# A change to a kernel

A Trainium2 kernel in Tile. Each change is traced through the code before it is run; then its result is given, and at the end why.

## The inputs

From the reference program:

~~~python
kernel_name = 'mk_metaformer_d2_conv_nhwc96_c05b38'
~~~

The reference program's inputs, by name, type and shape:

~~~text
x: float32 [8, 128, 128, 96]
L0_conv_w1: float32 [192, 96]
L0_conv_soa1_scale: float32 [1]
L0_conv_soa1_bias: float32 [1]
L0_conv_cw0: float32 [16, 9, 192, 2]
L0_conv_cw1: float32 [8, 4, 192, 2]
L0_conv_cw2: float32 [24, 13, 192, 2]
L0_conv_sp_w: float32 [48, 96]
L0_conv_bn_gamma: float32 [48]
L0_conv_bn_beta: float32 [48]
L0_conv_bn_mean: float32 [48]
L0_conv_bn_var: float32 [48]
L0_conv_fc1: float32 [36, 144]
L0_conv_mlp_scale: float32 [1]
L0_conv_mlp_bias: float32 [1]
L0_conv_fc2: float32 [576, 36]
L0_conv_w2: float32 [96, 192]
L0_ffn_W1: float32 [384, 96]
L0_ffn_b1: float32 [384]
L0_ffn_W2: float32 [96, 384]
L0_ffn_b2: float32 [96]
L1_conv_w1: float32 [192, 96]
L1_conv_soa1_scale: float32 [1]
L1_conv_soa1_bias: float32 [1]
L1_conv_cw0: float32 [16, 9, 192, 2]
L1_conv_cw1: float32 [8, 4, 192, 2]
L1_conv_cw2: float32 [24, 13, 192, 2]
L1_conv_sp_w: float32 [48, 96]
L1_conv_bn_gamma: float32 [48]
L1_conv_bn_beta: float32 [48]
L1_conv_bn_mean: float32 [48]
L1_conv_bn_var: float32 [48]
L1_conv_fc1: float32 [36, 144]
L1_conv_mlp_scale: float32 [1]
L1_conv_mlp_bias: float32 [1]
L1_conv_fc2: float32 [576, 36]
L1_conv_w2: float32 [96, 192]
L1_ffn_W1: float32 [384, 96]
L1_ffn_b1: float32 [384]
L1_ffn_W2: float32 [96, 384]
L1_ffn_b2: float32 [96]
~~~

## The kernel

This version passes the check below.

~~~python
from contextlib import ExitStack
import numpy as np
import concourse.bass as bass
import concourse.tile as tile
from concourse import mybir
from concourse._compat import with_exitstack
from concourse.masks import make_identity
F32 = mybir.dt.float32
F16 = mybir.dt.float16
F8 = mybir.dt.float8e5
AF = mybir.ActivationFunctionType
ALU = mybir.AluOpType
AX = mybir.AxisListType
PSUM = bass.MemoryType.PSUM
DRAM = bass.MemoryType.DRAM
B, H, W, C = 8, 128, 128, 96
M = 2 * C
NS = 3
SC = 48
RHID = 36
HID = 4 * C
NKW = W // 2 + 1
HH = H // 2
SCALES = ((16, 9), (8, 4), (24, 13))
NHS = sum(h for h, _ in SCALES)
NWS = sum(w for _, w in SCALES)
NG = 2 * NHS
GP = 112
RG = 8
RH = RG // 2
NRG = H // RG
KC = 4
NKC = NKW // KC
PACK = NKC // 2
GK = 68
UM = 48
UN = 8
NU = NG // UN
NA, NY = 3, 3
LAG = 3
UAHEAD, UPAUSE, UEND = 3, 18, 36
EVENTS_AFTER = ("P", 9)
WE = M + SC
NORM_ACT, NORM_ACT_TAIL = (4, 5, 6, 7), (1, 3, 4, 5, 6, 7)
CAST_ACT, CAST_ACT_TAIL = (0, 1, 2), (0,)
SD_POOL_RAMP = ((0, 1),)
TICK = (
    ("P", 0, 3), ("F", 7, 1), ("S", 6, 0), ("P", 3, 1), ("S", 22, -2), ("S", 2, 1),
    ("S", 23, -2), ("P", 1, 2), ("F", 8, 1), ("S", 3, 1), ("S", 7, 0), ("F", 12, 0),
    ("F", 13, 0), ("S", 8, 0), ("S", 16, -1), ("P", 4, 1), ("P", 12, -1), ("P", 13, -1),
    ("F", 0, 2), ("S", 17, -1), ("F", 14, 0), ("N", 0, 0), ("P", 5, 0), ("S", 9, 0),
    ("F", 9, 1), ("N", 1, 0), ("S", 18, -1), ("F", 15, 0), ("P", 14, -1), ("S", 19, -1),
    ("F", 10, 1), ("S", 0, 3), ("P", 15, -1), ("N", 2, 0), ("P", 16, -1), ("S", 10, 0),
    ("F", 16, 0), ("P", 6, 0), ("S", 11, 0), ("P", 17, -1), ("P", 7, 0), ("S", 12, 0),
    ("S", 4, 1), ("F", 11, 1), ("P", 18, -1), ("P", 8, 0), ("P", 19, -1), ("P", 2, 2),
    ("F", 17, 0), ("P", 20, -1), ("S", 20, -1), ("S", 5, 1), ("F", 18, 0), ("S", 13, 0),
    ("F", 1, 2), ("P", 9, 0), ("S", 21, -1), ("P", 10, 0), ("S", 1, 2), ("F", 2, 2),
    ("F", 3, 2), ("P", 11, 0), ("S", 14, 0), ("S", 15, 0), ("F", 4, 2), ("F", 5, 2),
    ("F", 6, 2),
)
GATE = {
    1: ((19, 0), (30, 1), (41, 2), (50, 3), (55, 4), (58, 5), (63, 6)),
    2: ((3, 7), (19, 8), (27, 9), (35, 10)),
}
RISE = (
    ("F", 12, 0), ("P", 5, 0), ("P", 13, -1), ("U", 0, 0), ("U", 1, 0), ("F", 13, 0),
    ("P", 1, 2), ("P", 14, -1), ("F", 8, 1), ("P", 6, 0), ("F", 9, 1), ("P", 15, -1),
    ("U", 2, 0), ("P", 16, -1), ("P", 17, -1), ("P", 18, -1), ("F", 14, 0), ("P", 19, -1),
    ("F", 10, 1), ("P", 7, 0), ("P", 20, -1), ("F", 0, 3), ("P", 8, 0), ("F", 15, 0),
    ("N", 0, 0), ("N", 1, 0), ("P", 0, 4), ("P", 9, 0), ("F", 1, 2), ("P", 10, 0),
    ("P", 11, 0), ("N", 2, 0), ("F", 16, 0), ("F", 2, 2), ("F", 17, 0), ("F", 3, 2),
    ("P", 12, 0), ("F", 4, 2), ("F", 11, 1), ("F", 5, 2), ("P", 2, 2), ("F", 6, 2),
    ("P", 3, 2), ("F", 7, 2), ("P", 4, 2), ("F", 18, 0),
)
RISE_GATE = {
    1: ((7, 0), (19, 1), (19, 2), (21, 3), (21, 4), (37, 5), (43, 6)),
    2: ((15, 7), (23, 8), (23, 9), (26, 10)),
}
FALL = (
    ("F", 7, 1), ("F", 0, 2), ("S", 6, 0), ("S", 0, 2), ("F", 18, -1), ("S", 1, 1),
    ("S", 7, 0), ("S", 15, -1), ("S", 16, -1), ("S", 8, 0), ("F", 8, 1), ("S", 23, -3),
    ("S", 9, 0), ("S", 2, 1), ("S", 3, 1), ("N", 0, 0), ("S", 20, -2), ("S", 21, -2),
    ("S", 10, 0), ("F", 12, 0), ("F", 1, 2), ("F", 13, 0), ("F", 9, 1), ("F", 10, 1),
    ("S", 17, -1), ("N", 1, 0), ("S", 11, 0), ("S", 12, 0), ("S", 13, 0), ("F", 14, 0),
    ("F", 2, 2), ("S", 18, -1), ("N", 2, 0), ("F", 3, 2), ("F", 15, 0), ("F", 16, 0),
    ("S", 4, 1), ("S", 5, 1), ("F", 4, 2), ("F", 5, 2), ("S", 22, -2), ("F", 17, 0),
    ("F", 6, 2), ("S", 19, -1), ("F", 11, 1), ("S", 14, 0),
)
RAMP = (
    ("P", 0, 4), ("U", 0, 0), ("U", 1, 0), ("P", 3, 2), ("P", 20, -1), ("P", 1, 4),
    ("P", 7, 1), ("P", 13, 0), ("P", 4, 2), ("U", 2, 0), ("N", 1, -1), ("N", 0, 0),
    ("P", 8, 1), ("P", 14, 0), ("N", 2, -1), ("P", 2, 3), ("P", 9, 1), ("P", 10, 1),
    ("P", 15, 0), ("P", 16, 0), ("P", 11, 1), ("P", 5, 2), ("P", 17, 0), ("P", 18, 0),
    ("P", 19, 0), ("P", 12, 1), ("P", 6, 2),
)
TAIL = (
    ("S", 16, -2), ("N", 1, -1), ("S", 9, -1), ("S", 21, -3), ("S", 17, -2), ("S", 1, 1),
    ("N", 2, -1), ("S", 10, -1), ("S", 4, 0), ("S", 22, -3), ("S", 5, 0), ("S", 11, -1),
    ("S", 18, -2), ("S", 19, -2), ("S", 2, 1), ("S", 3, 1), ("S", 12, -1), ("S", 13, -1),
    ("S", 6, 0), ("S", 20, -2), ("N", 0, 0), ("S", 7, 0), ("S", 14, -1), ("S", 23, -3),
    ("S", 8, 0), ("S", 15, -1), ("S", 0, 3),
)
RAMP_BANKS = {
    "pa0": 0, "pa1": 2, "pw0": 1, "pw1": 2, "pt_a": 1, "ps_u": 2, "ps_v0": 3, "ps_v1": 4,
}
BANKS = {
    "ps_g": 4, "ph": 3, "pl": 4, "pa0": 1, "pa1": 0, "pw0": 0, "pw1": 0, "pt_a": 0,
    "pf0": 1, "pf1": 0, "py0": 2, "py1": 2, "pz0": 3, "pz1": 4, "pi0": 3, "pi1": 4,
    "ps_r0": 3, "ps_r1": 4, "pt_c": 1, "pm0": 2, "pm1": 2, "pm2": 0, "po": 1, "px": 3,
    "pg": 3,
}
RISE_BANKS = {
    "ps_g": 3, "ph": 4, "pl": 3, "pa0": 2, "pa1": 0, "pw0": 0, "pw1": 2, "pt_a": 2, "pf0": 0, "pf1": 2, "py0": 1, "py1": 1, "pz0": 3, "pz1": 4, "pi0": 3, "pi1": 4, "px": 3, "pg": 4, "ps_u": 2, "ps_v0": 3, "ps_v1": 4,
}
FALL_BANKS = {
    "pf0": 0, "pf1": 2, "py0": 1, "py1": 1, "pz0": 3, "pz1": 4, "pi0": 4, "pi1": 3,
    "ps_r0": 3, "ps_r1": 4, "pt_c": 0, "pm0": 1, "pm1": 2, "pm2": 2, "po": 0, "px": 4,
}
TAIL_BANKS = {
    "ps_r0": 3, "ps_r1": 4, "pt_c": 1, "pm0": 1, "pm1": 2, "pm2": 2, "po": 0,
}
LAYER_INS = (
    "conv_w1", "conv_soa1_scale", "conv_soa1_bias", "cw", "conv_sp_w", "conv_bn_gamma",
    "conv_bn_beta", "conv_bn_mean", "conv_bn_var", "conv_fc1", "conv_mlp_scale",
    "conv_mlp_bias", "conv_fc2", "conv_w2", "ffn_W1", "ffn_b1", "ffn_W2", "ffn_b2",
)
def _cubic(t, a=-0.75):
    t = abs(t)
    if t <= 1.0:
        return (a + 2) * t**3 - (a + 3) * t**2 + 1.0
    if t < 2.0:
        return a * t**3 - 5 * a * t**2 + 8 * a * t - 4 * a
    return 0.0
def _resize_mat(old, new):
    m = np.zeros((new, old), np.float32)
    for j in range(new):
        s = j * (old - 1) / (new - 1)
        f = int(np.floor(s))
        for k in range(-1, 3):
            m[j, min(max(f + k, 0), old - 1)] += _cubic(s - (f + k))
    return m
def _constants():
    n = np.arange(128)
    ang = 2 * np.pi * ((n[:, None] * n[None, :]) % 128) / 128
    cos, sin = np.cos(ang), np.sin(ang)
    even, odd = np.arange(0, 65, 2), np.arange(1, 64, 2)
    bins = ((1, even), (-1, even[1:-1]), (1, odd), (-1, odd))
    f_w = np.concatenate([cos[:64, b] if c > 0 else -sin[:64, b] for c, b in bins], 1) / 128
    f_w = np.concatenate([f_w, f_w], 0)
    fwd, inv = [], []
    for p in range(2):
        c, s = cos[:HH, p::2], sin[:HH, p::2]
        fwd.append(np.block([[c, -s], [s, c]]))
        inv.append(np.block([[c.T, s.T], [-s.T, c.T]]))
    fwd0, inv0 = np.zeros((2, HH, 2, 2, 2, HH // 2)), np.zeros((2, 2, HH // 2, 2, 2, HH))
    for p in range(2):
        c, s = cos[:HH, p:HH:2].copy(), -sin[:HH, p:HH:2]
        two = np.full((1, HH // 2), 2.0)
        if p == 0:
            s[:, 0] = cos[:HH, HH]
            two[0, 0] = 1.0
        for b in range(2):
            fwd0[b, :, p, 0, b], fwd0[b, :, p, 1, b] = c, s
            inv0[0, b, :, p, b], inv0[1, b, :, p, b] = (c * two).T, (s * two).T
    fwd0, inv0 = fwd0.reshape(128, 2, 128), inv0.reshape(128, 2, 128)
    d = np.concatenate([cos[b] if c > 0 else -sin[b] for c, b in bins], 0) * 2 / 128
    d[0] /= 2
    d[32] /= 2
    d = d[:, :HH]
    rh = np.concatenate([_resize_mat(h, H) for h, _ in SCALES], 1).T
    rh0 = np.zeros((GP, 2, 2, HH // 2))
    for p in range(2):
        f = np.arange(p, HH, 2)
        rh0[:NHS, 0, p] = (rh[:, f] + rh[:, -f % 128]) / 2
        rh0[64:, 1, p] = (rh[:, f] - rh[:, -f % 128]) / 2
    rh0[:NHS, 1, 0, 0] = rh[:, HH]
    rh = np.concatenate([rh[:, 0::2], rh[:, 1::2]], 1)
    rh2 = np.zeros((GP, 128))
    rh2[:NHS] = rh
    rh2[64:] = rh
    rw = np.concatenate([_resize_mat(w, NKW) for _, w in SCALES], 1).T
    rw = np.concatenate([rw[:, odd], rw[:, even]], 1)
    rw4 = np.zeros((128, NKW))
    for i in range(M // UM):
        rw4[32 * i : 32 * i + NWS] = rw
    made = dict(
        dft=f_w, fwd=np.stack(fwd, 1), inv=np.stack(inv, 1), idft=d, rh=rh2, rw=rw4,
        fwd0=fwd0, inv0=inv0, rh0=rh0.reshape(GP, 128),
    )
    return {k: np.ascontiguousarray(v, dtype=np.float32) for k, v in made.items()}
def _bc(ap, n):
    p, a = ap.shape
    return ap.unsqueeze(2).to_broadcast([p, a, n])
def _bc_mid(ap, n):
    p, a = ap.shape
    return ap.unsqueeze(1).to_broadcast([p, n, a])
@with_exitstack
def metaformer_kernel(ctx: ExitStack, tc: tile.TileContext, x, cst, layers, out):
    nc = tc.nc
    mm = nc.tensor.matmul
    dram = ctx.enter_context(tc.tile_pool(name="dram", bufs=1, space=DRAM))
    const = ctx.enter_context(tc.tile_pool(name="const", bufs=1))
    pp = ctx.enter_context(tc.tile_pool(name="psum", bufs=1, space=PSUM))
    banks = dict(BANKS, ps_w=3)
    on_act, on_pool = {}, {}
    def bank2(name):
        return pp.tile([128, 2, 512], F32, name=name, tag=f"d{banks[name]}")
    def bank1(name):
        return pp.tile([128, 512], F32, name=name, tag=f"s{banks[name]}")
    nc.scalar.preload_act_table_set("natural_log_exp_and_others")
    ident = const.tile([128, 128], F32, name="ident")
    make_identity(nc, ident)
    ident8 = const.tile([128, 128], F8, name="ident8")
    nc.vector.tensor_copy(ident8, ident, saturate=False)
    kt = {}
    def constants(*names):
        for k in names:
            kt[k] = const.tile(list(cst[k].shape), F32, name=f"k_{k}")
            nc.sync.dma_start(kt[k], cst[k])
    ones = const.tile([128, 1], F32, name="ones")
    nc.vector.memset(ones, 1.0)
    mid = [dram.tile([W, H, C], F32, name=f"mid{b}") for b in range(B)]
    u_d = [dram.tile([NKW, GP, M], F32, name=f"u_d{l}") for l in range(len(layers))]
    a_d = [dram.tile([128, HH, 2, M], F32, name=f"a_d{i}") for i in range(NA)]
    y_d = [dram.tile([128, HH, 2, C], F32, name=f"y_d{i}") for i in range(NY)]
    def load_filters(l, p):
        cws[l] = us.tile([128, UM, NG], F32, name="cw")
        for i in range(M // UM):
            nc.sync.dma_start(cws[l][32 * i : 32 * i + NWS], p["cw"][:, i * UM : (i + 1) * UM, :])
    def filters(i):
        l, n0 = i // NU, i % NU * UN
        pu = bank2("ps_u")
        pss = [pu[:NKW, i, : UN * UM] for i in range(2)]
        pss += [bank1(f"ps_v{i}")[:NKW, : UN * UM] for i in range(2)]
        for i in range(M // UM):
            mm(
                pss[i].rearrange("p (n m) -> p n m", m=UM),
                kt["rw"][32 * i : 32 * i + NWS],
                cws[l][32 * i : 32 * i + NWS, :, n0 : n0 + UN].rearrange("p m n -> p n m"),
                start=True,
                stop=True,
            )
        yield
        u = us.tile([NKW, UN, M], F32, name="u", bufs=3)
        uv = u.rearrange("p n (i m) -> p i n m", m=UM)
        for i, ps in enumerate(pss):
            o = ps.rearrange("p (n m) -> p n m", m=UM)
            if i < 2:
                nc.scalar.copy(uv[:, i], o)
            else:
                nc.vector.tensor_copy(uv[:, i], o)
            if i == 1:
                yield
        n1 = n0 if n0 < NHS else 64 + n0 - NHS
        nc.sync.dma_start(u_d[l][:, n1 : n1 + UN, :], u)
        yield
    def padding(l):
        dst = u_d[l][:, NHS:64, :].rearrange("k (a n) m -> k a (n m)", n=4)
        nc.sync.dma_start(dst, _bc_mid(pad, 4))
    K1 = C + 1
    temps = [{}, {}]
    def load(l, name, shape, view):
        temps[l][name] = us.tile(shape, F32, name=name)
        nc.sync.dma_start(temps[l][name], view)
        return temps[l][name]
    def kept(l, name, shape, dtype=F32):
        wts[l][name] = const.tile(shape, dtype, name=f"{name}_{l}")
        return wts[l][name]
    def row(v, n):
        return v.partition_broadcast(n)
    def projection_weights(l, p):
        bva = load(l, "bva", [K1, SC], row(p["conv_bn_var"], K1))
        gam = load(l, "gam", [K1, SC], row(p["conv_bn_gamma"], K1))
        yield
        spw = load(l, "spw", [C, SC], p["conv_sp_w"])
        raw = us.tile([C, WE], F32, name="raw")
        nc.sync.dma_start(raw[:, :M], p["conv_w1"])
        yield
        bmu = load(l, "bmu", [K1, SC], row(p["conv_bn_mean"], K1))
        bet = load(l, "bet", [K1, SC], row(p["conv_bn_beta"], K1))
        yield
        soa_s = load(l, "soa_s", [128, 1], row(p["conv_soa1_scale"], 128))
        if l == 0:
            constants("dft")
        yield
        bns = us.tile([K1, SC], F32, name="bns")
        t0 = us.tile([K1, SC], F32, name="bn_t0")
        nc.vector.tensor_scalar(bva, bva, 1e-5, None, ALU.add)
        nc.scalar.activation(t0, bva, AF.Ln)
        nc.scalar.activation(bns, t0, AF.Exp, scale=-0.5)
        nc.vector.tensor_tensor(t0, bns, bns, ALU.mult)
        nc.vector.tensor_tensor(t0, t0, bva, ALU.mult)
        nc.vector.tensor_scalar(t0, t0, -0.5, 1.5, ALU.mult, ALU.add)
        nc.vector.tensor_tensor(bns, bns, t0, ALU.mult)
        nc.vector.tensor_tensor(bns, bns, gam, ALU.mult)
        nc.vector.tensor_tensor(raw[:, M:], spw, bns[:C], ALU.mult)
        cen = us.tile([C, C], F32, name="cen")
        nc.vector.tensor_scalar(cen, ident[:C, :C], -1.0 / C, None, ALU.add)
        temps[l]["cen"] = cen
        if l:
            yield
        ps = bank1("ps_w")
        mm(ps[:C, :WE], cen, raw, start=True, stop=True)
        w1 = kept(l, "w1", [K1, WE])
        nc.scalar.copy(w1[:C], ps[:C, :WE])
        nc.vector.memset(w1[C:], 0.0)
        nc.vector.tensor_tensor(t0, bmu, bns, ALU.mult)
        nc.vector.tensor_tensor(w1[C:, M:], bet[C:], t0[C:], ALU.subtract)
        nc.vector.tensor_scalar(kept(l, "dft", [128, 128]), kt["dft"], soa_s, None, ALU.mult)
        yield
    def other_weights(l, p):
        wt = wts[l]
        fc1g = load(l, "fc1g", [C, RHID], p["conv_fc1"][:C, :])
        fc1s = us.tile([2 * SC, RHID], F32, name="fc1s")
        nc.sync.dma_start(fc1s[:SC], p["conv_fc1"][C:, :])
        yield
        nc.sync.dma_start(fc1s[SC:], p["conv_fc1"][C:, :])
        nc.sync.dma_start(kept(l, "mlp_s", [GK, 1]), row(p["conv_mlp_scale"], GK))
        nc.vector.memset(kept(l, "fc1g", [C, GK]), 0.0)
        nc.vector.memset(kept(l, "fc1s", [2 * SC, GK]), 0.0)
        yield
        nc.sync.dma_start(kept(l, "mlp_b", [GK, 1]), row(p["conv_mlp_bias"], GK))
        dc = kept(l, "dc", [HH, 1])
        nc.sync.dma_start(dc, row(p["conv_soa1_bias"], HH))
        nc.vector.memset(kept(l, "fc2", [GK, NS * M]), 0.0)
        yield
        nc.sync.dma_start(wt["fc2"][:RHID], p["conv_fc2"])
        nc.sync.dma_start(kept(l, "w2a", [128, C]), p["conv_w2"][:128, :])
        yield
        nc.sync.dma_start(kept(l, "w2c", [128, C]), p["conv_w2"][64:, :])
        w2b = kept(l, "w2b", [128, C])
        nc.sync.dma_start(w2b[:64], p["conv_w2"][128:, :])
        yield
        nc.sync.dma_start(w2b[64:], p["conv_w2"][:64, :])
        ps = bank1("ps_w")
        mm(ps[:C, :RHID], temps[l]["cen"], fc1g, start=True, stop=True)
        nc.scalar.mul(wt["fc1g"][:, :RHID], ps[:C, :RHID], 1.0 / (H * W))
        nc.scalar.mul(wt["fc1s"][:, :RHID], fc1s, 1.0 / (H * W))
        nc.vector.tensor_scalar(dc, dc, 2.0, None, ALU.mult)
        yield
    def token_weights(l, p):
        wt = wts[l]
        f1 = load(l, "f1_f", [C, HID], p["ffn_W1"])
        yield
        f2 = load(
            l, "f2_f", [128, HID // 128, C], p["ffn_W2"].rearrange("(k p) c -> p k c", p=128)
        )
        yield
        b1 = load(l, "b1_f", [128, HID // 128], p["ffn_b1"].rearrange("(k p) -> p k", p=128))
        b2 = load(l, "b2_f", [128, C], p["ffn_b2"].partition_broadcast(128))
        yield
        yield
        for name, t in (("f1", f1), ("f2", f2), ("b1", b1), ("b2", b2)):
            nc.vector.tensor_copy(kept(l, f"{name}_q", list(t.shape), F8), t, saturate=False)
        nc.vector.tensor_copy(kept(l, "b1", [128, HID // 128]), wt["b1_q"])
        nc.vector.tensor_copy(kept(l, "b2", [128, C], F16), wt["b2_q"])
        yield
    def background():
        load_filters(0, layers[0])
        constants("rw")
        yield
        yield from other_weights(0, layers[0])
        for k in ("fwd", "rh", "inv", "rh0", "fwd0", "inv0", "idft"):
            constants(k)
            yield
        padding(0)
        yield
        load_filters(1, layers[1])
        yield
        yield from token_weights(0, layers[0])
        yield from projection_weights(1, layers[1])
        yield from other_weights(1, layers[1])
        yield from token_weights(1, layers[1])
    wts, cws = [{} for _ in layers], [None for _ in layers]
    xTs = [const.tile([C + 1, RG, 128], F32, name=f"xT{i}") for i in range(2)]
    for t in xTs:
        nc.vector.memset(t[C:], 1.0)
    rwT = const.tile([C, 2, 128], F32, name="rwT")
    nc.vector.memset(rwT, 0.0)
    eps = const.tile([128, 2, RG], F32, name="eps")
    for i, e in enumerate((1e-6, 1e-5)):
        nc.vector.memset(eps[:, i], e)
    ab = ctx.enter_context(tc.tile_pool(name="ab", bufs=2))
    early = ExitStack()
    us = early.enter_context(tc.tile_pool(name="us", bufs=1))
    pad = us.tile([NKW, 4 * M], F32, name="pad")
    nc.gpsimd.memset(pad, 0.0)
    def rows(ap, g, s):
        v = ap.rearrange("(a w) (s h) c -> w a s h c", a=2, s=2)
        return v[:, :, s, g * RH : (g + 1) * RH, :]
    def pixel_rows(ap, g, p, a):
        v = ap.rearrange("(a w) (s h) c -> w a s (h c)", a=2, s=2)
        h = g * RH + 2 * p
        return v[:, a, :, h * C : (h + 2) * C]
    class Norms:
        def __init__(self):
            self.st, self.slots = None, []
        def stats(self, slot, xt):
            if self.st is None:
                self.st = ab.tile([128, 2, RG, 6], F32, name="st")
            for j in range(RG):
                nc.vector.bn_stats(self.st[:, slot, j, :], xt[:, j, :])
            self.slots.append(slot)
            return self
        def steps(self):
            if not self.slots:
                yield from [None] * 3
                return
            sl = slice(min(self.slots), max(self.slots) + 1)
            def new(name):
                return ab.tile([128, 2, RG], F32, name=f"n_{name}")
            add, mult = ALU.add, ALU.mult
            tt, stt = nc.vector.tensor_tensor, nc.vector.scalar_tensor_tensor
            me, mo = self.st[:, sl, :, 1], self.st[:, sl, :, 4]
            d, v, a, rs, nb = (new(i) for i in ("d", "v", "a", "rs", "nb"))
            sm = ab.tile([128, 2, RG, 2], F32, name="n_sm")
            self.sm, self.a, self.rs, self.nb = sm, a, rs, nb
            d, v, a, rs, sm = (i[:, sl] for i in (d, v, a, rs, sm))
            tt(sm, self.st[:, sl, :, 1:3], self.st[:, sl, :, 4:6], add)
            tt(d, me, mo, ALU.subtract)
            stt(v, d, 0.25, d, mult, mult)
            stt(v, sm[:, :, :, 1], 1.0 / C, v, mult, add)
            tt(v, v, eps[:, sl], add)
            yield
            nc.scalar.activation(rs, v, AF.Ln)
            nc.scalar.activation(rs, rs, AF.Exp, scale=-0.5)
            yield
            stt(a, rs, -0.5, rs, mult, mult)
            tt(a, a, v, mult)
            stt(rs, a, 1.5, rs, add, mult)
            if 1 in self.slots:
                nb = self.nb[:, 1]
                stt(nb, self.sm[:, 1, :, 0], -0.5, self.rs[:, 1], mult, mult)
            yield
    class Job:
        def __init__(self, l, b):
            self.l, self.b, self.wt = l, b, wts[l]
            self.n = l * B + b
            self.src = x[b] if l == 0 else mid[b]
            self.dst = out[b] if l == len(layers) - 1 else mid[b]
            self.a, self.y = a_d[self.n % NA], y_d[self.n % NY]
    def pixels(jb, g):
        wt = jb.wt
        xt = ab.tile([128, 2, 2, 2 * C], F32, name="xt", bufs=3)
        for p in range(2):
            for a in range(2):
                nc.sync.dma_start(xt[64 * p : 64 * p + 64, a], pixel_rows(jb.src, g, p, a))
        yield
        if g == 0:
            jb.gs = ab.tile([C, NRG], F32, name="gs")
            jb.acc = ab.tile([128, 4, SC], F32, name="acc")
        xt = xt.rearrange("p a s (j c) -> p (a s j) c", c=C)
        nm = norms[-1].stats(0, xt)
        yield
        rs = nm.rs[:, 0]
        xn = ab.tile([128, RG, C], F32, name="xn_a")
        nc.gpsimd.tensor_tensor(xn, xt, _bc(rs, C), ALU.mult)
        yield
        pt = bank2("pt_a").rearrange("p a (r t) -> p (a r) t", t=128)[:C]
        for j in range(RG):
            nc.tensor.transpose(pt[:, j, :], xn[:, j, :], ident)
        yield
        xT = xTs[g % 2]
        nc.scalar.activation(xT[:C], pt, AF.Copy, accum_out=jb.gs[:, g : g + 1])
        yield
        sds = []
        for j in range(2):
            pw = bank2(f"pw{j}")[:, :, : 2 * WE]
            for a in range(2):
                for i in range(2):
                    o = pw[:, a, i * WE : (i + 1) * WE]
                    mm(o, xT[:, 4 * a + 2 * i + j, :], wt["w1"], start=True, stop=True)
            yield
            r = ab.tile([128, 2, 2, WE], F32, name="r")
            nc.scalar.activation(r.rearrange("p a s c -> p a (s c)"), pw, AF.Relu)
            yield
            xs = ab.tile([128, 2, 2, M], F32, name="xs")
            nc.scalar.activation(xs, r[:, :, :, :M], AF.Square)
            yield
            rc = r[:, :, :, M:].rearrange("p a s c -> p (a s) c")
            if g == 0 and j == 0:
                nc.gpsimd.tensor_copy(jb.acc, rc)
            else:
                nc.gpsimd.tensor_tensor(jb.acc, jb.acc, rc, ALU.add)
            yield
            sd = ab.tile([128, 2, 2, M], F32, name="sd")
            for e, op in enumerate((ALU.add, ALU.subtract)):
                on = nc.gpsimd if (j, e) in on_pool["sd"] else nc.vector
                on.tensor_tensor(sd[:, e], xs[:, 0], xs[:, 1], op)
            sds.append(sd)
            yield
        pas = []
        for j, sd in enumerate(sds):
            pa = bank2(f"pa{j}")[:, :, : 2 * M]
            for p in range(2):
                for e in range(2):
                    mm(
                        pa[64 * e : 64 * e + 64, p].rearrange("q (s m) -> q s m", m=M),
                        wt["dft"][64 * p : 64 * p + 64, 64 * e : 64 * e + 64],
                        sd[64 * p : 64 * p + 64, e],
                        start=True,
                        stop=True,
                    )
            pas.append(pa.rearrange("q p (s m) -> q p s m", m=M))
            yield
        at = ab.tile([128, RH, 2, M], F32, name="at")
        av = at.rearrange("q (p j) e m -> q p j e m", j=2)
        for j, pa in enumerate(pas):
            lo = ab.tile([128, 2, M], F32, name="lo")
            nc.scalar.copy(lo, pa[:, :, 1, :])
            yield
            nc.vector.tensor_tensor(av[:, :, j, 0, :], pa[:, :, 0, :], lo, ALU.add)
            nc.vector.tensor_tensor(av[:, :, j, 1, :], pa[:, :, 0, :], lo, ALU.subtract)
            if j == 0:
                yield
        nc.sync.dma_start(jb.a[:, g * RH : (g + 1) * RH], at)
        yield
    def gate(jb):
        wt = jb.wt
        gsum = ab.tile([C, 1], F32, name="gsum", bufs=1)
        nc.vector.tensor_reduce(gsum, jb.gs, AX.X, ALU.add)
        sacc = ab.tile([128, 2, SC], F32, name="sacc", bufs=1)
        nc.vector.tensor_tensor(sacc, jb.acc[:, :2], jb.acc[:, 2:], ALU.add)
        yield
        ps = bank1("ps_g")[: 2 * SC, 0:1]
        mm(ps, sacc.rearrange("p r s -> p (r s)"), ones, start=True, stop=True)
        yield
        ssum = ab.tile([2 * SC, 1], F32, name="ssum", bufs=1)
        nc.vector.tensor_copy(ssum, ps)
        yield
        ph = bank1("ph")[:GK, 0:1]
        mm(ph, wt["fc1g"], gsum, start=True, stop=False)
        mm(ph, wt["fc1s"], ssum, start=False, stop=True)
        yield
        hr = ab.tile([GK, 1], F32, name="hr", bufs=1)
        hm = ab.tile([GK, 1], F32, name="hm", bufs=1)
        nc.vector.tensor_scalar(hr, ph, 0.0, None, ALU.max)
        nc.vector.scalar_tensor_tensor(hm, hr, wt["mlp_s"], hr, ALU.mult, ALU.mult)
        nc.vector.tensor_tensor(hm, hm, wt["mlp_b"], ALU.add)
        yield
        pl = bank1("pl")[:C, : 2 * NS]
        for u in range(2):
            for s in range(NS):
                at = s * M + u * C
                mm(
                    pl[:, u * NS + s : u * NS + s + 1], wt["fc2"][:, at : at + C], hm,
                    start=True, stop=True,
                )
        yield
        lv = pl.rearrange("p (u s) -> p u s", s=NS)
        mx = ab.tile([C, 2], F32, name="mx", bufs=1)
        lg = ab.tile([C, 2, NS], F32, name="lg", bufs=1)
        nc.vector.tensor_reduce(mx, lv, AX.X, ALU.max)
        nc.vector.tensor_tensor(lg, lv, _bc(mx, NS), ALU.subtract)
        yield
        nc.scalar.activation(lg, lg, AF.Exp)
        yield
        den = mx
        nc.vector.tensor_reduce(den, lg, AX.X, ALU.add)
        nc.vector.reciprocal(den, den)
        h0 = 0
        for s, (h, _) in enumerate(SCALES):
            to = rwT.rearrange("p u (r h) -> p u r h", r=2)[:, :, :, h0 : h0 + h]
            r, d = (
                v.unsqueeze(2).unsqueeze(3).to_broadcast([C, 2, 2, h]) for v in (lg[:, :, s], den)
            )
            nc.vector.tensor_tensor(to, r, d, ALU.mult)
            h0 += h
        yield
        pg = bank1("pg")[:GP, :M]
        for u in range(2):
            nc.tensor.transpose(pg[:, u * C : (u + 1) * C], rwT[:, u, :GP], ident[:C, :C])
        yield
        rw = ab.tile([GP, M], F32, name="rw")
        nc.scalar.copy(rw, pg)
        jb.rw = rw
        yield
    def chunk(k):
        p0, c = (64, k) if k < PACK else (0, k - PACK)
        return k * KC, p0 + c * KC
    def frequencies(jb, k):
        wt = jb.wt
        k0, re = chunk(k)
        im, packed = re + 32, k == PACK
        n = KC + packed
        al = ab.tile([128, 2, KC, M], F32, name="al")
        ut = ab.tile([GP, KC + 1, M], F32, name="ut")
        av = jb.a.rearrange("k h e m -> h e k m")
        for p, first in enumerate((re, im)):
            for e in range(2):
                nc.sync.dma_start(al[64 * p : 64 * p + 64, e], av[:, e, first : first + KC])
        ud = u_d[jb.l].rearrange("k n m -> n k m")
        nc.sync.dma_start(ut[:, 1:], ud[:, k0 : k0 + KC])
        if packed:
            nc.sync.dma_start(ut[:, :1], ud[:, NKW - 1 :])
        yield
        nc.gpsimd.tensor_tensor(ut[:, -n:], ut[:, -n:], _bc_mid(jb.rw, n), ALU.mult)
        if packed:
            nc.vector.tensor_scalar(al[:HH, 0, 0, :], al[:HH, 0, 0, :], wt["dc"], None, ALU.add)
        yield
        alf = al.rearrange("p e k m -> p e (k m)")
        utf = ut.rearrange("p k m -> p (k m)")
        def filter_mm(j):
            pf = bank2(f"pf{j // 2}")
            for t in range(1 if packed and j == 0 else 0, 3):
                c0 = (j + 1) * M + 128 * t
                for i in range(2):
                    mm(
                        pf[:, i, t * 128 : (t + 1) * 128],
                        utf[64 * i : 64 * i + NHS, c0 : c0 + 128],
                        kt["rh"][64 * i : 64 * i + NHS, :],
                        start=True,
                        stop=True,
                    )
            return pf
        def filter_mm_packed():
            px = bank1("px").rearrange("p (t f) -> p t f", t=2)
            for t in range(2):
                pv = px[:, t, :256].rearrange("p (i b k) -> p i b k", b=2, k=HH // 2)
                for b in range(2):
                    c0 = (1 - b) * M + 128 * t
                    mm(
                        pv[:, :, b, :], utf[:, c0 : c0 + 128],
                        kt["rh0"].rearrange("p (i k) -> p i k", k=HH // 2),
                        start=True, stop=True,
                    )
            return px
        def fft_mm(j):
            py = bank2(f"py{j // 2}").rearrange("p a (b e k) -> p (a b) e k", e=2, k=128)
            pack = packed and j == 0
            for t in (0, 2, 1) if pack else range(3):
                c0 = j * M + 128 * t
                for e in range(2):
                    fe, f0 = kt["fwd"][:, e, :], kt["fwd0"][:, e, :]
                    parts = [(0, 128, f0 if pack and t == 0 else fe)]
                    if pack and t == 1:
                        parts = [(0, 64, f0), (64, 128, fe)]
                    for p0, p1, f in parts:
                        mm(py[p0:p1, t, e, :], alf[:, e, c0 + p0 : c0 + p1], f, start=True, stop=True)
            return py.rearrange("p t e (r k) -> p (t e) r k", k=HH)[:, :6]
        def filter_out(pf, px=None):
            cf = ab.tile([128, 2, 3, 128], F32, name="cf")
            pv = pf[:, :, : 3 * 128].rearrange("p r (t f) -> p r t f", f=128)
            if px is None:
                nc.scalar.copy(cf, pv)
                return cf
            xv = px[:, :, :256].rearrange("p t (r f) -> p r t f", f=128)
            nc.scalar.copy(cf[:, :, 0, :], xv[:, :, 0])
            nc.scalar.copy(cf[:64, :, 1, :], xv[:64, :, 1])
            nc.scalar.copy(cf[64:, :, 1, :], pv[64:, :, 1, :])
            nc.scalar.copy(cf[:, :, 2, :], pv[:, :, 2, :])
            return cf
        def products(yv, cf, pack):
            pr = ab.tile([128, 2, 6, 2, HH], F32, name="pr")
            cr, ci = (
                cf[:, i].rearrange("p t f -> p (t f)").rearrange("p (t k) -> p t k", k=HH)
                for i in range(2)
            )
            p0, p1 = pr[:, 0], pr[:, 1]
            crb = cr.unsqueeze(2).to_broadcast([128, 6, 2, HH])
            nc.vector.tensor_tensor(p0, yv, crb, ALU.mult)
            nc.vector.scalar_tensor_tensor(
                p1[:, :, 0, :], yv[:, :, 1, :], -1.0, ci, ALU.mult, ALU.mult
            )
            nc.vector.tensor_tensor(p1[:, :, 1, :], yv[:, :, 0, :], ci, ALU.mult)
            if pack:
                for q, te in ((slice(0, 64), slice(0, 3, 2)), (slice(64, 128), slice(0, 1))):
                    nc.vector.tensor_tensor(
                        p0[q, te, 1, :: HH // 2], yv[q, te, 1, :: HH // 2],
                        ci[q, te, :: HH // 2], ALU.mult,
                    )
            return pr
        def filtered(pr, pack):
            if pack:
                for q, te in ((slice(0, 64), slice(0, 3, 2)), (slice(64, 128), slice(0, 1))):
                    nc.gpsimd.memset(pr[q, 1, te, :, :: HH // 2], 0.0)
            xf = ab.tile([128, 3, 2, 128], F32, name="xf", bufs=3)
            nc.gpsimd.tensor_tensor(
                xf.rearrange("p t e f -> p (t e) f"),
                pr[:, 0].rearrange("p t r k -> p t (r k)"),
                pr[:, 1].rearrange("p t r k -> p t (r k)"),
                ALU.add,
            )
            return xf
        pf0 = filter_mm(0)
        yield
        pf1 = filter_mm(2)
        yield
        px = filter_mm_packed() if packed else None
        yield
        py0 = fft_mm(0)
        yield
        cf0 = filter_out(pf0, px)
        yield
        cf1 = filter_out(pf1)
        yield
        pr0 = products(py0, cf0, packed)
        yield
        xfs = [filtered(pr0, packed)]
        yield
        py1 = fft_mm(2)
        yield
        pr1 = products(py1, cf1, False)
        yield
        xfs.append(filtered(pr1, False))
        yield
        pz = [
            bank1(f"pz{t}")[:, : 4 * C].rearrange("p (j e c) -> p j e c", j=2, e=2)
            for t in range(2)
        ]
        for j, xf in enumerate(xfs):
            for e in range(2):
                for t in range(2):
                    q = slice(64 * t, 64 * t + 64)
                    mm(
                        pz[t][:, j, e, :], xf[q, 1, e, :], wt["w2b"][q],
                        start=j == e == 0, stop=False,
                    )
        yield
        for j, xf in enumerate(xfs):
            for e in range(2):
                for t in range(2):
                    mm(
                        pz[t][:, j, e, :], xf[:, 2 * t, e, :], wt["w2c" if t else "w2a"],
                        start=False, stop=j == e == 1,
                    )
        yield
        zt = ab.tile([128, 2, KC * C], F32, name="zt")
        for t in range(2):
            nc.scalar.copy(
                zt.rearrange("p e (j t c) -> p t j e c", j=2, t=2)[:, t], pz[t]
            )
        yield
        pi = [bank1(f"pi{e}") for e in range(2)]
        for e in range(2):
            if packed:
                mm(pi[e][:, :C], kt["inv0"][:, e, :], zt[:, e, :C], start=True, stop=True)
            lo = C * packed
            mm(pi[e][:, lo : KC * C], kt["inv"][:, e, :], zt[:, e, lo:], start=True, stop=True)
        yield
        yo = ab.tile([128, KC * C], F32, name="yo")
        nc.scalar.copy(yo, pi[0][:, : KC * C])
        yield
        yt = ab.tile([128, KC, 2, C], F32, name="yt")
        for s, op in enumerate((ALU.add, ALU.subtract)):
            nc.vector.tensor_tensor(
                yt[:, :, s, :],
                yo.rearrange("p (k c) -> p k c", c=C),
                pi[1][:, : KC * C].rearrange("p (k c) -> p k c", c=C),
                op,
            )
        yv = jb.y.rearrange("k h s c -> h k (s c)")
        yi = yt.rearrange("p k s c -> p k (s c)")
        for p, first in enumerate((re, im)):
            nc.sync.dma_start(yv[:, first : first + KC], yi[64 * p : 64 * p + 64])
        yield
    pools = []
    def tokens(jb, g):
        wt = jb.wt
        v = pools[0].tile([128, RH, 2, C], F32, name="v", bufs=3)
        nc.sync.dma_start(v, jb.y[:, g * RH : (g + 1) * RH])
        xr = pools[0].tile([128, 2, RH, C], F32, name="xr", bufs=5)
        for s in range(2):
            nc.sync.dma_start(xr[64 * s : 64 * s + 64], rows(jb.src, g, s))
        yield
        pr = [bank1(f"ps_r{p}")[:, : RH * C] for p in range(2)]
        for p in range(2):
            for s in range(2):
                q = slice(64 * p, 64 * p + 64)
                mm(
                    pr[p][64 * s : 64 * s + 64].rearrange("p (h c) -> p h c", c=C),
                    kt["idft"][q],
                    v[q, :, s, :],
                    start=True,
                    stop=True,
                )
        yield
        xv = xr.rearrange("p a h c -> p a (h c)")
        nc.vector.tensor_tensor(xv, _bc_mid(pr[0], 2), xv, ALU.add)
        for a, op in enumerate((ALU.add, ALU.subtract)):
            nc.vector.tensor_tensor(xv[:, a], xv[:, a], pr[1], op)
        yield
        x8 = xr.rearrange("p s h c -> p (s h) c")
        nm = norms[-1].stats(1, x8)
        yield
        xn = pools[0].tile([128, RG, C], F8, name="xn_c")
        for h in range(2):
            for j in range(RH * h, RH * h + RH):
                if j in on_act["norm"]:
                    nc.scalar.activation(
                        xn[:, j, :], x8[:, j, :], AF.Identity,
                        bias=nm.nb[:, 1, j : j + 1], scale=nm.rs[:, 1, j : j + 1],
                        saturate=False,
                    )
                else:
                    nc.vector.tensor_scalar(
                        xn[:, j, :], x8[:, j, :], nm.rs[:, 1, j : j + 1], nm.nb[:, 1, j : j + 1],
                        ALU.mult, ALU.add, saturate=False,
                    )
            yield
        pt = bank2("pt_c")[:C]
        for j in range(RG):
            o = pt[:, j // 4, (j % 4) * 128 : (j % 4 + 1) * 128]
            mm(o, xn[:, j, :], ident8, start=True, stop=True)
        yield
        xq = pools[0].tile([C, 2, 512], F8, name="xq")
        nc.scalar.activation(xq, pt, AF.Copy, saturate=False)
        yield
        h8 = pools[0].tile([128, 3, 1024], F8, name="h8")
        for k in range(3):
            pm = bank2(f"pm{k}")
            fk = wt["f1_q"][:, k * 128 : (k + 1) * 128]
            for s in range(2):
                mm(pm[:, s, :], fk, xq[:, s, :], start=True, stop=True)
            yield
            y16 = pools[0].tile([128, 2, 512], F16, name="y16", bufs=3)
            nc.scalar.copy(y16, pm)
            yield
            a16 = pools[0].tile([128, 2, 512], F16, name="a16", bufs=3)
            nc.vector.tensor_scalar(a16, y16, wt["b1"][:, k : k + 1], 0.0, ALU.add, ALU.max)
            yield
            hk = h8[:, k, :].rearrange("p (a b) -> p a b", a=2)
            if k in on_act["cast"]:
                nc.scalar.activation(hk, a16, AF.Copy, saturate=False)
            else:
                nc.gpsimd.tensor_copy(hk, a16, saturate=False)
            yield
        po = bank2("po")
        for j in range(RG):
            for k in range(3):
                mm(
                    po[:, j // 4, (j % 4) * C : (j % 4 + 1) * C],
                    h8[:, k, j * 128 : (j + 1) * 128],
                    wt["f2_q"][:, k, :],
                    start=k == 0,
                    stop=k == 2,
                )
        yield
        o16 = pools[0].tile([128, RG, C], F16, name="o16")
        ov, pv = o16.rearrange("p (a b) c -> p a (b c)", a=2), po[:, :, : RH * C]
        if on_act["out"]:
            nc.scalar.copy(ov, pv)
        else:
            nc.vector.tensor_copy(ov, pv)
        yield
        nc.vector.tensor_tensor(o16, o16, _bc_mid(wt["b2"], RG), ALU.add)
        yield
        y = pools[0].tile([128, 2, RH, C], F32, name="y")
        nc.gpsimd.tensor_tensor(y.rearrange("p s h c -> p (s h) c"), x8, o16, ALU.add)
        for s in range(2):
            nc.sync.dma_start(rows(jb.dst, g, s), y[64 * s : 64 * s + 64])
        yield
    stages = {"P": pixels, "F": frequencies, "S": tokens}
    offset = {"P": 0, "F": NRG + LAG, "S": 2 * (NRG + LAG) + 2}
    def group(i):
        i -= UAHEAD
        return min(i, NU - 1) if i < UPAUSE else min(i - UPAUSE + NU, 2 * NU - 1)
    jobs = [Job(l, b) for l in range(len(layers)) for b in range(B)]
    first, behind = max(a for _, _, a in RAMP), -min(a for _, _, a in TAIL)
    at, given, norms = {}, {}, []
    on_act.update(norm=NORM_ACT, cast=CAST_ACT, out=True)
    on_pool.update(sd=SD_POOL_RAMP)
    n = NRG * len(jobs)
    def advance(stage, step, last):
        for i in range(given.get((stage, step), 0), last + 1):
            if (stage, i) not in at:
                if stage == "N":
                    at[stage, i] = norms[i].steps()
                elif stage == "G":
                    at[stage, i] = gate(jobs[i])
                elif stage == "U":
                    at[stage, i] = filters(i)
                else:
                    at[stage, i] = stages[stage](jobs[i // NRG], i % NRG)
            next(at[stage, i])
            given[stage, step] = i + 1
    offset["N"], offset["U"] = -first, 0
    with tc.manual_schedule():
        advance("P", 0, 0)
        start = projection_weights(0, layers[0])
        for _ in start:
            pass
        events = background()
        for t in range(-first, n + offset["S"] + behind + 1):
            norms.append(Norms())
            if t < offset["F"] - 4:
                order, places, late_steps = RAMP, RAMP_BANKS, {}
            elif t < offset["S"] - 2:
                order, places, late_steps = RISE, RISE_BANKS, RISE_GATE
                on_pool.update(sd=())
            elif t < n + 2:
                order, places, late_steps = TICK, BANKS, GATE
            elif t <= n + offset["F"]:
                order, places, late_steps = FALL, FALL_BANKS, {}
            else:
                order, places, late_steps = TAIL, TAIL_BANKS, {}
                on_act.update(norm=NORM_ACT_TAIL, cast=CAST_ACT_TAIL, out=False)
            banks.update(places)
            if t == UEND:
                padding(1)
                early.close()
                pools.append(ctx.enter_context(tc.tile_pool(name="sb", bufs=2)))
            gates = {}
            for late, into in late_steps.items():
                if (t - late) % NRG == NRG - 1 and 0 <= t - late < n:
                    for place, step in into:
                        gates.setdefault(place, []).append((step, (t - late) // NRG))
            for place, (stage, step, ahead) in enumerate(order):
                for gate_step, image in gates.get(place, ()):
                    advance("G", gate_step, image)
                i = t - offset[stage] + ahead
                last = i if stage == "N" else group(i) if stage == "U" else min(i, n - 1)
                advance(stage, step, last)
                if (stage, step) == EVENTS_AFTER:
                    if t >= 0:
                        next(events, None)
def kernel(**inputs):
    import concourse.bacc as _bacc
    from concourse.bass_utils import run_bass_kernel_spmd as _run
    nc = _bacc.Bacc("TRN2", target_bir_lowering=False, num_devices=1)
    arrays = {}
    def give(name, a):
        a = np.ascontiguousarray(a)
        arrays[f"in_{name}_dram"] = a
        dt = mybir.dt.from_np(a.dtype)
        return nc.dram_tensor(f"in_{name}_dram", a.shape, dt, kind="ExternalInput").ap()
    x = give("x", np.asarray(inputs["x"]).transpose(0, 2, 1, 3))
    cst = {k: give(f"c_{k}", v) for k, v in _constants().items()}
    layers = []
    for l in range(2):
        p = {}
        for name in LAYER_INS:
            if name == "cw":
                cw = np.zeros((NWS, M, 2, NHS), np.float32)
                hs = ws = 0
                for s, (h, w) in enumerate(SCALES):
                    v = np.asarray(inputs[f"L{l}_conv_cw{s}"])
                    cw[ws : ws + w, :, :, hs : hs + h] = v.transpose(1, 2, 3, 0)
                    hs, ws = hs + h, ws + w
                a = cw.reshape(NWS, M, NG)
            else:
                a = np.asarray(inputs[f"L{l}_{name}"]).T
            p[name] = give(f"L{l}_{name}", a)
        layers.append(p)
    out = nc.dram_tensor("out_0_dram", (B, W, H, C), F32, kind="ExternalOutput").ap()
    with tile.TileContext(nc) as tc:
        metaformer_kernel(tc, x, cst, layers, out)
    r = _run(nc, [arrays], core_ids=[0])
    return np.ascontiguousarray(r.results[0]["out_0_dram"].transpose(0, 2, 1, 3))
~~~

## The check

Each version is built for the chip and then run in the instruction-level simulator with its race detector on. The run must end, and the outputs must be finite and agree with the reference within bounds. A version can fail by a data race, a semaphore race, a deadlock, NaN or inf, wrong values, a read of memory that it has not written, or a refusal by the build. The simulator fills memory that was never written with NaN and refuses most reads of bytes that still belong to an earlier tile. Tile gives a tile its slot at its first write; tiles of one tag take their slots in the order in which the code first writes them, while other ready work may be reordered; a deadlock over slots is found when the kernel is built.

## Change 1, to the kernel above

~~~diff
--- before.py
+++ after.py
@@ -360,8 +360,8 @@
         constants("rw")
         yield
         yield from other_weights(0, layers[0])
-        for k in ("fwd", "rh", "inv", "rh0", "fwd0", "inv0", "idft"):
-            constants(k)
+        for k in ("fwd", "rh"), ("inv", "rh0"), ("fwd0", "inv0"), ("idft",):
+            constants(*k)
             yield
         padding(0)
         yield
@@ -851,7 +851,7 @@
             nc.sync.dma_start(rows(jb.dst, g, s), y[64 * s : 64 * s + 64])
         yield
     stages = {"P": pixels, "F": frequencies, "S": tokens}
-    offset = {"P": 0, "F": NRG + LAG, "S": 2 * (NRG + LAG) + 2}
+    offset = {"P": 0, "F": NRG + LAG, "S": 2 * (NRG + LAG)}
     def group(i):
         i -= UAHEAD
         return min(i, NU - 1) if i < UPAUSE else min(i - UPAUSE + NU, 2 * NU - 1)
~~~

### Trace

1. Hunk 1: seven one-constant segments of `background()` become four. This touches the SP queue, the `k_*` tiles and the time of every later background segment. Hunk 2: `offset["S"]` goes from 40 to 38. This touches token indices, the RISE/TICK boundary, `pools[0]`, the `y_d` reads and the loop end.

2. Hunk 2, source data: `F` offset is 16+3 = 19. RISE now ends at t=35. At t=36, TICK's `("S", 0, 3)` gives i = 36-38+3 = 1, so groups 0 and 1 start. Does image 0's `y_d` exist by then? `("F", 18, 0)` reaches i=15 at t=34, so all its stores precede these reads.

3. Hunk 2, pool: `pools.append(...)` runs under `t == UEND` (36), before that tick's order loop, so `pools[0]` exists at the first token step. Filter work: NG=96, NU=12. `group(32)` gives i=29, so min(29-18+12, 23)=23, and the last group starts and finishes at t=32, inside RISE. Hunk 2's start is clean. The tail loop bound also moves with `offset["S"]`.

4. Hunk 1, segment count. `next(events, None)` fires once per tick from t=0, so segment k runs at t=k-1. Before: 1 (`rw`) + 6 (`other_weights`) + 7 + 1 (`padding(0)`) = 15, so `load_filters(1, ...)` was segment 16, at t=15. Now 1+6+4+1 = 12, so it is segment 13, at t=12.

5. The constants themselves: `fwd`/`rh` load at t=7, `inv`/`rh0` at 8, `fwd0`/`inv0` at 9, `idft` at 10. Frequency matmuls start later, in RISE (t≥15), so moving the constants earlier is harmless. The total is now 35 segments, ending at t=34, before `early.close()`.

6. Does the earlier `load_filters(1)` collide with layer 0's filters? `cws[l] = us.tile([128, UM, NG], F32, name="cw")` is in `us`, with bufs=1, so both layers share one slot. `filters(i)` reads `cws[0]` for i=0..11. `group(t)` = t-3, so i=9 is read at t=12, i=10 at t=13, i=11 at t=14. Formerly the t=15 load followed the last read. Now the load at t=12, after `("P", 9, 1)`, precedes the reads of groups 10 and 11 in code.

7. Could the new tile overwrite bytes still needed? The layer 0 tile has later readers, so its slot stays occupied until group 11's matmuls. The layer 1 `nc.sync.dma_start(cws[l]...)` therefore waits for them. The wait points forward, and that alone need not be fatal: RAMP's `ps_u` at place 1 already takes `d2` before `("P", 20, -1)` at place 4 finishes reading `pa1`. The question is whether the queues close a cycle.

8. Follow the queues. The Trainium skill (DMA page) says a semaphore wait for a DMA happens on the issuing sequencer before dispatch, so SP stops at the `cw` load and later SP DMAs stay behind it. At t=13, place 0 `("P", 0, 4)` loads `xt` for group 17 on SP: stuck. Place 5 `("P", 1, 4)` runs `bn_stats` on that `xt` on VectorE: waits. The Trainium skill states that VectorE's queue is strict FIFO, so later VectorE work waits too.

9. Is group 11's matmul reachable without VectorE? At t=14, `("U", 0, 0)` writes `ps_u`, bank tag `d2`, held by `pa1` of group 14-1=13. That is released only by P step 20 of group 13, VectorE adds at t=14 place 4, behind the t=13 `bn_stats`. So: `cw` load on SP waits for group 11's matmul; that waits for VectorE's P20; that is behind `bn_stats`; that waits for the `xt` load; that is behind the `cw` load. The cycle is closed.

10. Could SP run the `xt` load first? The body is under `tc.manual_schedule()`, whose order is the code's; nothing printed moves the load past t=14.

11. Weighing: hunk 2 holds at each place traced. Hunk 1 pulls the second `cw` tile three ticks forward, ahead of two readers of the single slot. No race or stale read is expected first, since the slot wait blocks the overwrite. The forecast is a circular wait over the `cw` slot, probably reported at build.

Verdict before the run: it deadlocks (chance of passing: 5 in 100).

### Result

The version deadlocked.

~~~text
DeadlockException: Deadlock detected!
Tile cw_1610 (needed by I-1611, InstDMACopy from kernel.py::229) is waiting for a slot of tag 'cw' (without tag= or offset=, a tile's tag is its name) of pool 'us' (bufs=1); all of that tag's slots are held by cw_370.
If the tiles on a line above must be live at the same time, raise bufs= for their tag or give some of them another tag.
  line 946, in kernel: with tile.TileContext(nc) as tc:
~~~

## Trying a fix

Steps 6 to 9 found this fault: `cw_1610` (layer 1, needed by `I-1611`) waits for `cw_370` (layer 0) in pool `us`, `bufs=1`. The load must follow group 11's reads (t=14) without lengthening `background()`, so it moves behind `token_weights(0, ...)`.

~~~diff
--- before.py
+++ after.py
@@ -366,7 +366,7 @@
         padding(0)
         yield
+        yield from token_weights(0, layers[0])
         load_filters(1, layers[1])
         yield
-        yield from token_weights(0, layers[0])
         yield from projection_weights(1, layers[1])
         yield from other_weights(1, layers[1])
~~~

The layer 1 `cw` load becomes segment 18, at t=17: after group 11's reads at t=14 and before group 12's at t=21. The total stays 35 segments, ending at t=34, ahead of `early.close()` and the first `sb` writes at t=36; three restored yields would overrun that. The main remaining risk is a fault the first one hid: a wait around `ps_w` at t=23 or 29, or at the earlier TICK start. Both look like turns that passed before. Chance of passing: 88 in 100.

The patched version passed the check.

The run confirms that the patched version builds and passes the check; it was not run on a chip. The patch cures the fault and keeps both hunks, but gives up the early load of the second `cw` tile, which now comes two ticks later than before the change, behind the layer 0 `token_weights`. No run tested the offset of 38, or the claim about three restored yields, alone.

## Why change 1 failed

The deciding rule is that a tag of a `bufs=1` pool whose tiles pass no `bufs=` of their own has one slot, so a new tile waits for the last reader of the old one, and that reader must be reachable without the wait. It comes from the code and the message. Before the change, the seven one-constant segments put `load_filters(1, layers[1])` at t=15, one tick after group 11's matmuls; nothing else in `background()` guarded that order.

On a chip. The build stops while the instructions are being ordered, so no program exists and nothing reaches a chip.

The trace in hindsight. Steps 4 and 6 decided it, by recounting the segments and setting the load against the reads of groups 10 and 11, and steps 8 and 9 supply the cycle that makes the forward wait fatal. Recounted against `RAMP` and `RAMP_BANKS`, their numbers hold. The message names the slot and its holder but not that chain, so the chain remains a derivation from the code. Step 10 rests on `tc.manual_schedule()` keeping the code's order, which the result fits. The offset of 38, which steps 2 and 3 cleared, stays in the patched version, and that version passes with it. Step 5's count bears on a repair as well: the patched version ends the background work before the first `sb` writes, which the offset moves to t=36, and no run shows what a later end would do.

To carry over. When segments of a tick-driven background generator are merged or removed, recount the tick of every later segment, and check whether a load into a `bufs=1` tag still comes after the last reader of the previous tile in code order. Where it comes earlier, check that this reader can be reached without anything queued behind the load; only a closed cycle is fatal.
